# A change to a kernel

A Trainium2 kernel in raw Bass. Each change is traced through the code before it is run; then its result is given, and at the end why.

## The inputs

From the reference program:

~~~python
kernel_name = 'mk_audio_tower_d1_tok_audfeat512_r4_9cf363'
~~~

The reference program's inputs, by name, type and shape:

~~~text
x: float32 [64, 750, 2]
L0_tok_W: float32 [256, 128]
L0_tok_b: float32 [128]
L0_tok_gamma: float32 [128]
L0_tok_beta: float32 [128]
L0_attn_in_proj_w: float32 [384, 128]
L0_attn_in_proj_b: float32 [384]
L0_attn_out_proj_w: float32 [128, 128]
L0_attn_out_proj_b: float32 [128]
L0_attn_t: float32 [8]
L0_ffn_router_w: float32 [16, 128]
L0_ffn_gate_w: float32 [16, 128, 256]
L0_ffn_up_w: float32 [16, 128, 256]
L0_ffn_down_w: float32 [16, 256, 128]
~~~

## The kernel

This version passes the check below. Parts that the changes do not touch are left out, as marked.

~~~python
from contextlib import ExitStack
import numpy as np
import concourse.bass as bass
from concourse import mybir
F32 = mybir.dt.float32
U32 = mybir.dt.uint32
I32 = mybir.dt.int32
ALU = mybir.AluOpType
ACT = mybir.ActivationFunctionType
AX_X = mybir.AxisListType.X
P = 128
B = 64
S = 10
T = S // 2
D = 128
H = 8
DH = D // H
E = 16
F = 256
TOPK = 2
TOK = B * S
CHUNKS = S + 1
WROW = 2 * F + F
MAXB = TOK // P
NOV = (TOK * TOPK - E) // P
# ... lines 26 to 34 stand in the diff
FAR = -1e30
C_ID = 0
C_TRI = C_ID + P
C_ONE = C_TRI + P
# ... lines 39 to 47 stand in the diff
C_TOK = C_DST + TOPK * T
C_WQKV = C_TOK + T
C_WOUT = C_WQKV + 3 * D
C_WROUTE = C_WOUT + D
C_WBACK = C_WROUTE + E
C_BQKV = C_WBACK + D
C_END = C_BQKV + 3
def constants():
    p = np.arange(P)
    c = np.zeros((P, C_WQKV), np.float32)
    c[:, C_ID:C_ID + P] = np.eye(P)
    c[:, C_TRI:C_TRI + P] = p[:, None] < p[None, :]
    c[:, C_ONE:C_ONE + P] = 1.0
# ... lines 61 to 69 stand in the diff
    dst = TOPK * np.arange(T)[None, :] + np.arange(TOPK)[:, None]
    c[:, C_DST:C_TOK] = dst.reshape(1, -1) + TOPK * T * p[:, None]
    c[:, C_TOK:C_WQKV] = P * np.arange(T)[None, :] + p[:, None]
    return c
def audio_tower(nc, first, rows_d, gb, t_head, table, toks, expert_w, out):
    with ExitStack() as ctx:
        def sb(name, shape, dt=F32):
            return ctx.enter_context(nc.sbuf_tensor(name, shape, dt))
        def sem(name):
            return ctx.enter_context(nc.semaphore(name))
        ps = ctx.enter_context(nc.psum_tensor("ps", [P, 8, 512], F32))
        xw = sb("xw", [P, CHUNKS * B + 2 * D])
        xT = xw[:, 0:CHUNKS * B]
        tokW = xw[:, CHUNKS * B:].rearrange("p (c d) -> p c d", c=2)
        tokB = sb("tokB", [P, 2 * D])
# ... lines 85 to 123 stand in the diff
        oh = sb("oh", [P, T, TOPK, E])
        count0 = sb("count0", [1, E])
        chosen = sb("chosen", [1, E])
        gap = sb("gap", [P, T])
        ed = sb("ed", [P, T])
        ed1 = sb("ed1", [P, T])
# ... lines 130 to 139 left out
        eor = sb("eor", [1, NOV])
        eor2 = sb("eor2", [1, NOV])
# ... lines 142 to 150 stand in the diff
        ys = sb("ys", [P, SENT, D])
        yb = sb("yb", [P, T, TOPK, D])
        iota = sb("iota", [P, TOK + NEAR * P])
        comb = prod[:, 2:T, :].rearrange("p t c -> p (t c)")[:, 0:TAIL * TOK].rearrange("p (n c) -> p n c", n=TAIL)
        yt = sb("yt", [P, TAIL, D])
        acc = sb("acc", [P, T, D])
# ... lines 157 to 163 left out
        in_head = sem("in_head")
# ... lines 165 to 170 left out
        s_filled = sem("s_filled")
        dv = sem("dv")
# ... lines 173 to 183 left out
        q_ready = sem("q_ready")
        v_ps = sem("v_ps")
        v_ready = sem("v_ready")
        bias_ready = sem("bias_ready")
        prod_first = sem("prod_first")
        prod_ready = sem("prod_ready")
        sT_ps = sem("sT_ps")
        sT_ready = sem("sT_ready")
# ... lines 192 to 204 stand in the diff
        wrc_ps = sem("wrc_ps")
        wrc_ready = sem("wrc_ready")
        wor_ps = sem("wor_ps")
        wor_ready = sem("wor_ready")
        twin_ready = sem("twin_ready")
        w_ready = sem("w_ready")
# ... lines 211 to 213 left out
        rank_ps = sem("rank_ps")
        cnt_ps = sem("cnt_ps")
        slot_ready = sem("slot_ready")
# ... lines 217 to 220 left out
        xg_ps = sem("xg_ps")
# ... lines 222 to 227 left out
        xsT_ready = sem("xsT_ready")
# ... lines 229 to 242 left out
        ident = cst[:, C_ID:C_ID + P]
        outW = cst[:, C_WOUT:C_WOUT + D]
        routeW = cst[:, C_WROUTE:C_WROUTE + E]
        KEYS, VALUES, QUERIES = 0, 2, 6
# ... lines 247 to 253 stand in the diff
        HALVES = ((0, 3), (3, T))
        def products(engine, i, query, a=0, b=S):
# ... lines 256 to 262 left out
        def weighted_values(engine, i, weights):
            return engine.tensor_tensor(
                prodv[:, i % 3, :].rearrange("p (n d) -> p n d", d=DH),
                v[:, :].rearrange("p (n d) -> p n d", d=DH),
                weights.unsqueeze(2).broadcast_to([P, S * H, DH]), ALU.mult)
# ... lines 268 to 272 left out
        def stream_ps(t):
            return ps[:, HEADS[t % 2], P:P + D]
        def ranks_ps():
            return ps[:, ROUTE, 0:TOPK * E]
        def combined(t):
# ... lines 278 to 287 stand in the diff
            if e < NEAR:
                engine.wait_ge(meta_in, 16)
            else:
                engine.wait_ge(xs_in[e - NEAR], 16)
        block = ctx.enter_context(nc.Block())
# ... lines 293 to 299 stand in the diff
                         blank[:, :, :].rearrange("p r c -> p (r c)").unsqueeze(1)
                         .broadcast_to([P, ROWS // P // FILL, FILL * ROW])).then_inc(s_filled, 16)
# ... lines 302 to 304 left out
            sp.dma_start(iota[:, :], toks.partition_broadcast(P)).then_inc(in_toks, 16)
            sp.wait_ge(zeros_set, 1)
# ... lines 307 to 318 left out
            weights = sp.value_load(ctl[0:1, 1:2], min_val=0, max_val=E - 1) * WROW
# ... lines 320 to 326 left out
            with sp.If(n_over > 1):
                with sp.Fori(1, NOV) as i:
                    with sp.If(i < n_over):
                        row = sp.snap(sp.value_load(ctl[0:1, bass.ds(i + (1 + NOV), 1)],
                                                    min_val=0, max_val=ROWS // P - 1) * P)
                        weights = sp.snap(sp.value_load(ctl[0:1, bass.ds(i + 1, 1)],
# ... lines 333 to 342 left out
        def _(pool):
# ... lines 344 to 354 left out
            pool.wait_ge(h_ready, 2)
            nc.gpsimd.tensor_tensor(hb[:, :, :], h[:, :, :], gbo[:, 2, :].unsqueeze(1).broadcast_to([P, T, D]),
# ... lines 357 to 376 stand in the diff
                nc.gpsimd.indirect_dma_start(
                    out=ybuf, out_offset=bass.IndirectOffsetOnAxis(ap=xs[:, e, D:D + 1].bitcast(U32), axis=0),
                    in_=ys[:, e, :], in_offset=None, bounds_check=TOPK * TOK - 1,
                    oob_is_err=False).then_inc(y_out, 16)
        @block.scalar
        def _(act):
# ... lines 383 to 392 left out
            nc.scalar.copy(wrc[:, :], ps[:, IDLE, 2 * P:2 * P + E]).then_inc(wrc_ready, 1)
            act.wait_ge(wor_ps, 1)
            nc.scalar.copy(wor[:, :], ps[:, IDLE, 3 * P:3 * P + E]).then_inc(wor_ready, 1)
            for t in range(0, T, 2):
                act.wait_ge(xnT_ps, t + 1)
                nc.scalar.copy(*twice(t)).then_inc(xnT_even, 1)
            act.wait_ge(qk_ps, 1)
# ... lines 400 to 412 stand in the diff
            def take_heads(i):
                act.wait_ge(o_ps, i + 1)
                nc.scalar.activation(oT[:, i, :], ps[:, HEADS[i % 2], 0:P], ACT.Identity,
                                     bias=cst[:, C_BQKV + 2:C_BQKV + 3]).then_inc(oT_ready, 1)
            def take_residual():
# ... lines 418 to 484 stand in the diff
                    with act.If(i < n_over):
                        act.wait_ge(xsT_ps, i + (BLK - NEAR))
                        nc.scalar.copy(xsT[:, 0, :], ps[:, ROWS_T, 0:P]).then_inc(xsT_ready, 1)
# ... lines 488 to 494 left out
        def _(dve):
            count = [0]
            def mark(ins):
                count[0] += 1
                ins.then_inc(dv, 1)
                return count[0]
            def need(step):
                dve.wait_ge(dv, step)
# ... lines 503 to 548 left out
            normal(4, a1, b1)
            for t in range(1, T, 2):
# ... lines 551 to 567 stand in the diff
            dve.wait_ge(k_ready, 1)
            def multiply(i, a, b):
                products(nc.vector, i, ps[:, QUERIES, i * P:(i + 1) * P], a, b).then_inc(prod_first, 1)
            def minus_max(i):
                b = i % 2
                dve.wait_ge(scores_ps, i + 1)
                s = weights_of(i).rearrange("p (k h) -> p k h", h=H)
                need(mark(nc.vector.tensor_reduce(mx[:, b, :], s.rearrange("p k h -> p h k"), AX_X, ALU.max)))
                nc.vector.tensor_tensor(s, s, mx[:, b, :].unsqueeze(1).broadcast_to([P, S, H]),
                                        ALU.subtract).then_inc(sub_ready, 1)
            def softmax(i):
                b = i % 2
                dve.wait_ge(exp_ready, i + 1)
                s = weights_of(i).rearrange("p (k h) -> p k h", h=H)
# ... lines 582 to 588 stand in the diff
                    dve.wait_ge(o_ps, i - 2)
                weighted_values(nc.vector, i, weights_of(i)).then_inc(wv_ready, 1)
            def stream_stats(t):
                dve.wait_ge(a_ps, t + 1)
                need(mark(nc.vector.bn_stats(stats[:, t, :], stream_ps(t))))
                nc.vector.bn_aggr(mv[:, t, :], stats[:, t, :]).then_inc(stats_ready, 1)
            def route(i):
                dve.wait_ge(lg_ps, i + 1)
                lg = logits_ps(i)
                nc.vector.max(top[:, i, :], lg).then_inc(top_ready, 1)
                dve.wait_ge(top_ready, i + 1)
                need(mark(nc.vector.max_index(topi[:, i, :], top[:, i, :], lg)))
# ... lines 601 to 607 stand in the diff
                rank = ranks_ps().rearrange("p (j e) -> p j e", j=TOPK)
                need(mark(nc.vector.tensor_tensor(
                    spick[:, t, :, :, :], oh[:, t, :, :].unsqueeze(2).broadcast_to([P, TOPK, TOPK, E]),
                    rank.unsqueeze(1).broadcast_to([P, TOPK, TOPK, E]), ALU.mult)))
                with nc.allow_low_precision(reason="row numbers: whole, below 2**24, so exact in fp32 and uint32"):
                    nc.vector.tensor_reduce(slot[:, t, :], spick[:, t, :, :, :].rearrange("p j i e -> p j (i e)"),
                                            AX_X, ALU.add).then_inc(slot_ready, 1)
            def place(t):
                nc.vector.tensor_reduce(pose[:, t, :], spick[:, t, :, :, 0:NEAR].rearrange("p j i e -> p e (j i)"),
                                        AX_X, ALU.add).then_inc(pose_ready, 1)
            def near_slots(t, a=0, b=NEAR):
                dve.wait_ge(in_toks, 16)
                dve.wait_ge(pose_ready, t + 1)
                nc.vector.tensor_tensor(
                    near[:, t, a * P:b * P].rearrange("p (e s) -> p e s", s=P),
                    iota[:, TOK + a * P:TOK + b * P].rearrange("p (e s) -> p e s", s=P),
                    pose[:, t, a:b].unsqueeze(2).broadcast_to([P, b - a, P]), ALU.is_equal).then_inc(near_ready, 1)
            for i in range(ON_DVE):
                multiply(i, 0, S // 2)
# ... lines 627 to 668 stand in the diff
            dve.wait_ge(xg_ps, 1)
            nc.vector.tensor_copy(xsT[:, 0, :], near_rows(0, 1)).then_inc(xg_ready, 1)
            dve.wait_ge(xg_ps, 2)
            nc.vector.tensor_copy(xsT[:, 1:NEAR, :].rearrange("p e s -> p (e s)"),
# ... lines 673 to 680 stand in the diff
                                                  ALU.is_gt)))
                need(mark(nc.vector.tensor_reduce(nov[:, :], ovm[:, :, :], AX_X, ALU.add)))
# ... lines 683 to 702 left out
            def gated(b, e):
                dve.wait_ge(sg_ready, e + 1)
                nc.vector.tensor_tensor(hidT[:, b, :], sg[:, b, :], ps[:, GATE[b], F:2 * F],
                                        ALU.mult).then_inc(hid_ready, 1)
            def result(e):
                landed(dve, e)
                dve.wait_ge(y_ps, e + 1)
                nc.vector.tensor_scalar(ys[:, e, :], ps[:, RESULT[e % 2], 0:D], xs[:, e, D + 1:D + 2], None,
                                        ALU.mult).then_inc(y_ready, 1)
            def spread(n, e):
                nc.vector.tensor_scalar(comb[:, n, :], iota[:, 0:TOK], xs[:, e, D + 2:D + 3], xs[:, e, D + 1:D + 2],
                                        ALU.is_equal, ALU.mult).then_inc(comb_ready, 1)
            count_over()
            gated(0, 0)
# ... lines 717 to 730 stand in the diff
                    with dve.If(i < n_over):
                        gated(0, i + E)
                        dve.wait_ge(xs_over, i * 32)
# ... lines 734 to 744 stand in the diff
                nc.vector.tensor_tensor(fin[:, a:b, :], acc[:, a:b, :],
                                        ps[:, COMBINED[n], 0:(b - a) * D].rearrange("p (t d) -> p t d", d=D),
                                        ALU.add).then_inc(fin_ready, 1)
        @block.tensor
        def _(pe):
            mm = nc.tensor.matmul
# ... lines 751 to 758 left out
            for t in range(T):
                mm(ps[:, t, 0:D], ones[:, :], tokB[:, 0:D], start=True, stop=False)
                for c in range(2):
                    a = (2 * t + c) * B
                    last = mm(ps[:, t, 0:D], xT[:, a:a + P], tokW[:, c, :], start=False, stop=(c == 1))
# ... lines 764 to 786 left out
            for part, bank, n in ((1, KEYS, 8), (0, QUERIES, 2 * ON_DVE)):
                w = cst[:, C_WQKV + part * D:C_WQKV + (part + 1) * D]
                mm(ps[:, bank, 0:n * B], w, xnT[:, 0:n, 0, :], start=(part == 1), stop=True)
                mm(ps[:, bank + 1, 0:TOK - n * B], w, xnT[:, n:S, 0, :], start=(part == 1), stop=True).then_inc(qk_ps, 1)
            for k in range(S):
                last = values(k)
            last.then_inc(v_ps, 1)
# ... lines 794 to 817 stand in the diff
                pe.wait_ge(q_ready, 1)
                pe.wait_ge(hb_ready, 1)
                for t in range(4):
# ... lines 821 to 836 stand in the diff
                last.then_inc(o_ps, 1)
            def logits(i):
                mm(logits_ps(i), hbT[:, i, :], wrc[:, :], start=True, stop=False)
# ... lines 840 to 912 stand in the diff
                    last = mm(ps[:, GATE[b], c * P:(c + 1) * P], w[:, c * P:(c + 1) * P], xsT[:, r, :],
                              start=True, stop=True)
                last.then_inc(g_ps, 1)
            def down(b, r, w, e):
                pe.wait_ge(hid_ready, e + 1)
                for c in range(2):
                    last = mm(ps[:, RESULT[r], 0:D], hidT[:, b, c * P:(c + 1) * P],
                              w[:, 2 * F + c * D:2 * F + (c + 1) * D], start=(c == 0), stop=(c == 1))
                last.then_inc(y_ps, 1)
            def weights(e):
                return expW[:, e * WROW:(e + 1) * WROW] if e < E else expO[:, :]
            def block_gate_up(e):
                if e < NEAR:
                    pe.wait_ge(xg_ready, min(e, 1) + 1)
                else:
# ... lines 928 to 934 stand in the diff
                elif e >= 2:
                    pe.wait_ge(yt_ready, e - 1 - SENT)
                if e == 1:
                    pe.wait_ge(xg_ready, 2)
                down(e % 3, e % 2, weights(e), e)
            def rows_T(e):
                if e > NEAR:
# ... lines 942 to 965 stand in the diff
            with pe.If(n_over > 1):
                with pe.Fori(1, NOV) as i:
                    with pe.If(i < n_over):
                        pe.wait_ge(xs_over, i * 32)
                        nc.tensor.transpose(ps[:, ROWS_T, 0:P], xs[:, 0, 0:D], ident).then_inc(xsT_ps, 1)
                        pe.wait_ge(xsT_ready, i + (BLK - NEAR))
# ... lines 972 to 975 left out
def kernel(x, L0_tok_W, L0_tok_b, L0_tok_gamma, L0_tok_beta, L0_attn_in_proj_w, L0_attn_in_proj_b,
# ... lines 977 to 989 left out
    tok_w = _np.asarray(L0_tok_W).reshape(2, P, D).transpose(1, 0, 2).reshape(P, 2 * D)
    data = {
# ... lines 992 to 998 stand in the diff
        "toks": _np.concatenate([_np.arange(TOK), (_np.arange(NEAR)[:, None] * TOK + _np.arange(P)[None, :] + 1).ravel()]
                                ).astype(_np.float32),
# ... lines 1001 to 1004 left out
    for name in _ARGS:
        v = a(data[name])
        arrays[name + "_dram"] = v
        args.append(nc.dram_tensor(name + "_dram", v.shape, _mybir.dt.from_np(v.dtype), kind="ExternalInput").ap())
# ... lines 1009 to 1012 left out
~~~

## The check

Each version is built for the chip and then run in the instruction-level simulator with its race detector on. The run must end, and the outputs must be finite and agree with the reference within bounds. A version can fail by a data race, a semaphore race, a deadlock, NaN or inf, wrong values, a read of memory that it has not written, or a refusal by the build. The simulator fills memory that was never written with NaN and refuses most reads of bytes that still belong to an earlier tile.

## Change 1, to the kernel above

~~~diff
--- before.py
+++ after.py
@@ -26,9 +26,10 @@
 BLK = E + 1
 ROWS = E * TOK
 ROW = D + 3
-TAIL = 5
+TAIL = 4
 SENT = BLK - TAIL
-NEAR = 4
+NEAR = 3
+XBUF = 4
 FILL = 10
 EPS_TOK = 1e-3
 EPS_LN = 1e-5
@@ -39,9 +40,9 @@
 C_HEAD = C_ONE + P
 C_IOTA = C_HEAD + (2 * S - 1) * H
 C_EBASE = C_IOTA + E
-C_PAR = C_EBASE + TOPK * E
-C_DIST = C_PAR + P
-C_HALF = C_DIST + T * S
+C_REST = C_EBASE + TOPK * E
+C_DIST = C_REST + P
+C_HALF = C_DIST + T * 2
 C_THR = C_HALF + T
 C_BLK = C_THR + MAXB - 1
 C_DST = C_BLK + NOV
@@ -61,9 +62,8 @@
     c[:, C_HEAD + (S - 1) * H:C_HEAD + S * H] = (p[:, None] // DH == np.arange(H)[None, :]) * DH ** -0.5
     c[:, C_IOTA:C_IOTA + E] = np.arange(E)
     c[0, C_EBASE:C_EBASE + E] = np.arange(E) * TOK + 1
-    c[0:2, C_PAR:C_PAR + P] = np.arange(2)[:, None] == p[None, :] // B
-    q = 2 * np.arange(T)[None, :, None] + np.arange(2)[:, None, None]
-    c[0:2, C_DIST:C_DIST + T * S] = (-(q - np.arange(S)[None, None, :]) ** 2.0).reshape(2, T * S)
+    c[:, C_REST:C_REST + P] = p[:, None] >= p[None, :]
+    c[0:S * H, C_DIST:C_DIST + T * 2] = -(np.arange(T * 2)[None, :] - np.arange(S).repeat(H)[:, None]) ** 2.0
     c[:, C_HALF:C_HALF + T] = -0.5
     c[:, C_THR:C_THR + MAXB - 1] = P * np.arange(1, MAXB)
     c[:, C_BLK:C_BLK + NOV] = np.arange(NOV)
@@ -85,39 +85,41 @@
         ones = sb("ones", [P, P])
         zeros = sb("zeros", [P, P])
         gbo = sb("gbo", [P, 3, D])
-        headT = sb("headT", [2, H])
+        headT = sb("headT", [S * H, 1])
         cst = sb("cst", [P, C_END])
         expW = sb("expW", [P, E * WROW])
         stats = sb("stats", [P, T, 6])
         mv = sb("mv", [P, T, 2])
         mve = sb("mve", [P, T])
         rstd = sb("rstd", [P, T])
-        nmr = sb("nmr", [P, T])
+        nmr = sb("nmr", [P, 1])
         lnv = sb("lnv", [P, T])
-        negm = sb("negm", [P, T])
+        negm = sb("negm", [P, 1])
         eps = sb("eps", [P, 1])
         pg = sb("pg", [P, T, D])
         h = sb("h", [P, T, D])
         hb = sb("hb", [P, T, D])
         xn = sb("xn", [P, T, D])
         xnT = sb("xnT", [P, S, 2, B])
-        qT = sb("qT", [P, 2 * P])
+        qT = sb("qT", [P, 3 * P])
         hbT = sb("hbT", [P, T, P])
         rs = sb("rs", [P, E])
         wrc = sb("wrc", [P, E])
         wor = sb("wor", [P, E])
         kT = sb("kT", [P, TOK])
         actw = sb("actw", [1, 1])
-        sig = sb("sig", [2, 4, H])
-        bias = sb("bias", [2, T, S * H])
+        sig = sb("sig", [S * H, 4])
+        bias = sb("bias", [S * H, T * 2])
         prod = sb("prod", [P, T, S * P])
         sT = sb("sT", [S * H, T, P])
         mx = sb("mx", [P, 2, H])
         den = sb("den", [P, 2, H])
         rden = sb("rden", [P, 2, H])
+        pn = sb("pn", [P, 2, S * H])
         v = sb("v", [P, S * D])
         prodv = sb("prodv", [P, 3, S * D])
         oT = sb("oT", [P, T, P])
+        h2 = sb("h2", [P, T, D])
         pay = sb("pay", [P, TOPK, T, ROW])
         top = sb("top", [P, T, 8])
         topi = sb("topi", [P, T, 8], U32)
@@ -142,9 +144,9 @@
         ctl = sb("ctl", [1, 1 + 2 * NOV], I32)
         blank = sb("blank", [P, FILL, ROW])
         pose = sb("pose", [P, T, NEAR])
-        near = prod[:, 0:2, :].rearrange("p t c -> p (t c)").rearrange("p (t c) -> p t c", t=T)
+        near = prod[:, 0:2, :].rearrange("p t c -> p (t c)")[:, 0:T * NEAR * P].rearrange("p (t c) -> p t c", t=T)
         xs = sb("xs", [P, BLK, ROW])
-        xsT = sb("xsT", [P, NEAR, P])
+        xsT = sb("xsT", [P, XBUF, P])
         sg = sb("sg", [P, 3, F])
         hidT = sb("hidT", [P, 3, F])
         expO = sb("expO", [P, WROW])
@@ -192,13 +194,21 @@
         scores_ps = sem("scores_ps")
         sub_ready = sem("sub_ready")
         exp_ready = sem("exp_ready")
+        pn_ready = sem("pn_ready")
+        wv_pool = sem("wv_pool")
         wv_ready = sem("wv_ready")
         o_ps = sem("o_ps")
         oT_ready = sem("oT_ready")
         a_ps = sem("a_ps")
         al = sem("al")
+        last = sem("last")
         stats_ready = sem("stats_ready")
-        x2_ready = sem("x2_ready")
+        ln_ready = sem("ln_ready")
+        h2_ready = sem("h2_ready")
+        gap_ready = sem("gap_ready")
+        x2_pool = sem("x2_pool")
+        x2_last = sem("x2_last")
+        w1_made = sem("w1_made")
         hbT_ps = sem("hbT_ps")
         hbT_ready = sem("hbT_ready")
         rs_ready = sem("rs_ready")
@@ -247,7 +257,8 @@
         SCORES = (5, 0, 4, 3, 6)
         HEADS, ROUTE = (1, 7), 2
         IDLE = 5
-        ON_DVE = 3
+        ON_DVE = 2
+        ON_POOL = 2
         NEAR_ROWS = 5
         COMBINED = (0, 4)
         GATE, ROWS_T, RESULT = (3, 6, 7), 2, (1, 5)
@@ -278,10 +289,6 @@
             n = int(t >= HALVES[1][0])
             c = (t - HALVES[n][0]) * D
             return ps[:, COMBINED[n], c:c + D]
-        def base_matmuls(t):
-            nc.tensor.matmul(combined(t), ident, hb[:, t, :], start=t in (HALVES[0][0], HALVES[1][0]), stop=False,
-                             skip_group_check=True)
-            nc.tensor.matmul(combined(t), oT[:, t, :], outW, start=False, stop=True, skip_group_check=True)
         def near_rows(a, b):
             return ps[:, COMBINED[0], 3 * D:3 * D + P] if a == 0 else ps[:, NEAR_ROWS, a * P:b * P]
         def landed(engine, e):
@@ -293,7 +300,7 @@
         @block.sync
         def _(sp):
             sp.dma_start(xw[:, :], first).then_inc(in_first, 16)
-            sp.dma_start(headT[:, :], t_head.partition_broadcast(2)).then_inc(in_head, 16)
+            sp.dma_start(headT[:, :], t_head).then_inc(in_head, 16)
             sp.wait_ge(s_blank, 2)
             sp.wait_ge(in_table, 16)
             sp.dma_start(disp.rearrange("(p n r) c -> p n (r c)", p=P, r=FILL),
@@ -357,20 +364,45 @@
                                     ALU.add).then_inc(hb_ready, 1)
             pool.wait_ge(k_ready, 1)
             pool.wait_ge(q_ready, 1)
-            for i in range(ON_DVE, T):
+            def multiply(i):
                 products(nc.gpsimd, i, qT[:, (i - ON_DVE) * P:(i - ON_DVE + 1) * P]).then_inc(prod_ready, 1)
-            pool.wait_ge(s_filled, 16)
-            for t in range(T):
-                pool.wait_ge(x2_ready, t + 1)
-                nc.gpsimd.tensor_copy(pay[:, 1, t, 0:D], pay[:, 0, t, 0:D]).then_inc(twin_ready, 1)
+            def weigh(i):
+                pool.wait_ge(v_ready, 1)
+                pool.wait_ge(pn_ready, i + 1)
+                weighted_values(nc.gpsimd, i, pn[:, i, :]).then_inc(wv_pool, 1)
+            def normalised(t):
+                pool.wait_ge(ln_ready, t + 1)
+                pool.wait_ge(h2_ready, t + 1)
+                nc.gpsimd.tensor_scalar(pay[:, :, t, 0:D], h2[:, t, :].unsqueeze(1).broadcast_to([P, TOPK, D]),
+                                        mv[:, t, 0:1], rstd[:, t:t + 1], ALU.subtract, ALU.mult).then_inc(x2_pool, 1)
+            def twin(t):
+                pool.wait_ge(x2_last, 1)
+                nc.gpsimd.tensor_copy(pay[:, 1, t, 0:D], pay[:, 0, t, 0:D]).then_inc(x2_pool, 1)
+            def dispatch(t):
                 pool.wait_ge(w_ready, t + 1)
+                nc.gpsimd.tensor_tensor(pay[:, 1, t, D + 1:D + 2], ed[:, t:t + 1], pay[:, 0, t, D + 1:D + 2],
+                                        ALU.mult).then_inc(w1_made, 1)
                 pool.wait_ge(slot_ready, t + 1)
+                pool.wait_ge(x2_pool, t + 1)
                 for j in range(TOPK):
                     if j == 1:
-                        pool.wait_ge(twin_ready, t + 1)
+                        pool.wait_ge(w1_made, t + 1)
                     nc.gpsimd.indirect_dma_start(
                         out=sent, out_offset=bass.IndirectOffsetOnAxis(ap=slot[:, t, j:j + 1], axis=0),
                         in_=pay[:, j, t, :], in_offset=None).then_inc(s_disp, 16)
+            multiply(2)
+            multiply(3)
+            weigh(0)
+            weigh(1)
+            multiply(4)
+            normalised(0)
+            pool.wait_ge(s_filled, 16)
+            dispatch(0)
+            for t in range(1, T - 1):
+                normalised(t)
+                dispatch(t)
+            twin(T - 1)
+            dispatch(T - 1)
             pool.wait_ge(y_clear, 16)
             for e in range(SENT):
                 pool.wait_ge(y_ready, e + 1)
@@ -400,13 +432,17 @@
             nc.scalar.activation(kT[:, :], ps[:, KEYS:KEYS + 2, :].rearrange("p a b -> p (a b)")[:, 0:TOK],
                                  ACT.Identity, bias=cst[:, C_BQKV + 1:C_BQKV + 2]).then_inc(k_ready, 1)
             act.wait_ge(qk_ps, 2)
-            nc.scalar.copy(qT[:, :], ps[:, QUERIES + 1, 0:2 * P]).then_inc(q_ready, 1)
+            nc.scalar.copy(qT[:, :], ps[:, QUERIES + 1, 0:3 * P]).then_inc(q_ready, 1)
             act.wait_ge(v_ps, 1)
             nc.scalar.copy(v[:, :], ps[:, VALUES:VALUES + 3, :].rearrange("p a b -> p (a b)")[:, 0:S * D]
                            ).then_inc(v_ready, 1)
             def take_scores(i):
                 act.wait_ge(sT_ps, i + 1)
-                nc.scalar.copy(sT[:, i, :], ps[0:S * H, SCORES[i], P:2 * P]).then_inc(sT_ready, 1)
+                if i == 0:
+                    act.wait_ge(bias_ready, 1)
+                for r in range(2):
+                    nc.scalar.activation(sT[:, i, r * B:(r + 1) * B], ps[0:S * H, SCORES[i], P + r * B:P + (r + 1) * B],
+                                         ACT.Identity, bias=bias[:, 2 * i + r:2 * i + r + 1]).then_inc(sT_ready, 1)
             def exponent(i):
                 act.wait_ge(sub_ready, i + 1)
                 nc.scalar.activation(weights_of(i), weights_of(i), ACT.Exp).then_inc(exp_ready, 1)
@@ -418,67 +454,87 @@
                 act.wait_ge(hbT_ps, 1)
                 nc.scalar.copy(hbT[:, 0:4, :].rearrange("p t b -> p (t b)"), ps[:, HEADS[0], :])
                 nc.scalar.copy(hbT[:, 4, :], ps[:, HEADS[1], 2 * P:3 * P]).then_inc(hbT_ready, 1)
-            def normalised(t):
+            def deviation(t):
                 act.wait_ge(stats_ready, t + 1)
                 nc.scalar.activation(lnv[:, t:t + 1], mv[:, t, 1:2], ACT.Ln, bias=eps[:, :]).then_inc(al, 1)
-                nc.scalar.activation(negm[:, t:t + 1], mv[:, t, 0:1], ACT.Copy, scale=-1.0)
-                act.wait_ge(al, 6 * t + 1)
-                nc.scalar.activation(rstd[:, t:t + 1], lnv[:, t:t + 1], ACT.Exp, scale=-0.5).then_inc(al, 1)
-                act.wait_ge(al, 6 * t + 2)
-                nc.scalar.activation(nmr[:, t:t + 1], negm[:, t:t + 1], ACT.Copy,
-                                     scale=rstd[:, t:t + 1]).then_inc(al, 1)
+                act.wait_ge(al, 3 * t + 1)
+                nc.scalar.activation(rstd[:, t:t + 1], lnv[:, t:t + 1], ACT.Exp, scale=-0.5).then_inc(ln_ready, 1)
+            def residual(t):
+                act.wait_ge(a_ps, t + 1)
+                nc.scalar.copy(h2[:, t, :], stream_ps(t)).then_inc(h2_ready, 1)
+            def shares(t):
+                act.wait_ge(gap_ready, t + 1)
+                act.wait_ge(ln_ready, t + 1)
                 nc.scalar.activation(ed[:, t:t + 1], gap[:, t:t + 1], ACT.Exp,
                                      scale=rstd[:, t:t + 1]).then_inc(al, 1)
-                act.wait_ge(al, 6 * t + 3)
+                act.wait_ge(al, 3 * t + 2)
+                nc.scalar.activation(ed1[:, t:t + 1], ed[:, t:t + 1], ACT.Ln, bias=ones[:, 0:1]).then_inc(al, 1)
+                act.wait_ge(al, 3 * t + 3)
+                nc.scalar.activation(pay[:, 0, t, D + 1:D + 2], ed1[:, t:t + 1], ACT.Exp, scale=-1.0).then_inc(w_ready, 1)
+            def last_normalised(t):
+                nc.scalar.activation(negm[:, :], mv[:, t, 0:1], ACT.Copy, scale=-1.0).then_inc(last, 1)
+                act.wait_ge(ln_ready, t + 1)
+                act.wait_ge(last, 1)
+                nc.scalar.activation(nmr[:, :], negm[:, :], ACT.Copy, scale=rstd[:, t:t + 1]).then_inc(last, 1)
+                act.wait_ge(last, 2)
                 nc.scalar.activation(pay[:, 0, t, 0:D], stream_ps(t), ACT.Identity,
-                                     bias=nmr[:, t:t + 1], scale=rstd[:, t:t + 1]).then_inc(x2_ready, 1)
-                act.wait_ge(al, 6 * t + 4)
-                nc.scalar.activation(ed1[:, t:t + 1], ed[:, t:t + 1], ACT.Ln, bias=ones[:, 0:1]).then_inc(al, 1)
-                act.wait_ge(al, 6 * t + 5)
-                nc.scalar.activation(pay[:, 0, t, D + 1:D + 2], ed1[:, t:t + 1], ACT.Exp, scale=-1.0).then_inc(al, 1)
-                act.wait_ge(al, 6 * t + 6)
-                nc.scalar.activation(pay[:, 1, t, D + 1:D + 2], ed[:, t:t + 1], ACT.Copy,
-                                     scale=pay[:, 0, t, D + 1:D + 2]).then_inc(w_ready, 1)
+                                     bias=nmr[:, :], scale=rstd[:, t:t + 1]).then_inc(x2_last, 1)
             take_scores(0)
             exponent(0)
             take_scores(1)
-            take_residual()
             exponent(1)
             take_scores(2)
+            take_residual()
             exponent(2)
             take_heads(0)
             take_scores(3)
-            normalised(0)
+            exponent(3)
             take_heads(1)
-            exponent(3)
+            deviation(0)
+            residual(0)
+            shares(0)
+            deviation(1)
+            shares(1)
+            residual(1)
             take_scores(4)
-            normalised(1)
             take_heads(2)
             exponent(4)
-            normalised(2)
+            deviation(2)
+            residual(2)
+            shares(2)
             take_heads(3)
-            normalised(3)
+            residual(3)
+            deviation(3)
             take_heads(4)
-            normalised(4)
+            shares(3)
+            residual(4)
+            deviation(4)
+            last_normalised(4)
+            shares(4)
             nc.scalar.activation(actw[:, :], ones[0:1, 0:1], ACT.Silu)
             def take_rows(e):
                 act.wait_ge(xsT_ps, e - NEAR + 1)
-                nc.scalar.copy(xsT[:, e % NEAR, :], ps[:, ROWS_T, 0:P]).then_inc(xsT_ready, 1)
+                nc.scalar.copy(xsT[:, e % XBUF, :], ps[:, ROWS_T, 0:P]).then_inc(xsT_ready, 1)
             def silu(b, e):
                 act.wait_ge(g_ps, e + 1)
                 nc.scalar.activation(sg[:, b, :], ps[:, GATE[b], 0:F], ACT.Silu).then_inc(sg_ready, 1)
             def take_result(b, n, e):
                 act.wait_ge(y_ps, e + 1)
                 nc.scalar.copy(yt[:, n, :], ps[:, RESULT[b], 0:D]).then_inc(yt_ready, 1)
-            for e in range(2):
+            for e in range(NEAR):
                 silu(e, e)
-            for e in range(BLK):
+            take_rows(NEAR)
+            take_rows(NEAR + 1)
+            silu(0, NEAR)
+            take_rows(NEAR + 2)
+            silu(1, NEAR + 1)
+            for e in range(NEAR, BLK):
+                if e >= SENT:
+                    take_result(e % 2, e - SENT, e)
+                if e + 3 < BLK:
+                    take_rows(e + 3)
                 if e + 2 < BLK:
                     silu((e + 2) % 3, e + 2)
-                if e >= SENT:
-                    take_result(e % 2, e - SENT, e)
-                if e + NEAR < BLK:
-                    take_rows(e + NEAR)
             n_over = act.value_load(ctl[0:1, 0:1], min_val=0, max_val=NOV)
             with act.If(n_over > 1):
                 with act.Fori(1, NOV) as i:
@@ -551,17 +607,14 @@
                 dve.wait_ge(xnT_ps, t + 1)
                 nc.vector.tensor_copy(*twice(t)).then_inc(xnT_odd, 1)
             dve.wait_ge(in_head, 16)
-            need(mark(nc.vector.tensor_tensor(sig[:, 0, :], headT[:, :], headT[:, :], ALU.mult)))
-            need(mark(nc.vector.scalar_tensor_tensor(sig[:, 1, :], sig[:, 0, :], 2.0, sig[:, 0, :],
+            need(mark(nc.vector.tensor_tensor(sig[:, 0:1], headT[:, :], headT[:, :], ALU.mult)))
+            need(mark(nc.vector.scalar_tensor_tensor(sig[:, 1:2], sig[:, 0:1], 2.0, sig[:, 0:1],
                                                      ALU.mult, ALU.mult)))
-            need(mark(nc.vector.tensor_scalar(sig[:, 2, :], sig[:, 1, :], 1e-37, None, ALU.max)))
-            need(mark(nc.vector.reciprocal(sig[:, 3, :], sig[:, 2, :])))
+            need(mark(nc.vector.tensor_scalar(sig[:, 2:3], sig[:, 1:2], 1e-37, None, ALU.max)))
+            need(mark(nc.vector.reciprocal(sig[:, 3:4], sig[:, 2:3])))
             dve.wait_ge(in_table, 16)
-            need(mark(nc.vector.tensor_tensor(
-                bias[:, :, :].rearrange("r t (k h) -> r (t k) h", h=H),
-                cst[0:2, C_DIST:C_DIST + T * S].unsqueeze(2).broadcast_to([2, T * S, H]),
-                sig[:, 3, :].unsqueeze(1).broadcast_to([2, T * S, H]), ALU.mult)))
-            nc.vector.tensor_scalar(bias[:, :, :], bias[:, :, :], FAR, None, ALU.max).then_inc(bias_ready, 1)
+            nc.vector.tensor_scalar(bias[:, :], cst[0:S * H, C_DIST:C_DIST + T * 2], sig[:, 3:4], FAR,
+                                    ALU.mult, ALU.max).then_inc(bias_ready, 1)
             nc.vector.tensor_copy(pay[:, :, :, D].bitcast(U32), cst[:, C_DST:C_TOK].rearrange("p (j t) -> p j t", j=TOPK))
             nc.vector.tensor_copy(pay[:, :, :, D + 2], cst[:, C_TOK:C_WQKV].unsqueeze(1).broadcast_to([P, TOPK, T]))
             dve.wait_ge(qk_ps, 2)
@@ -582,7 +635,11 @@
                 need(mark(nc.vector.tensor_reduce(den[:, b, :], s.rearrange("p k h -> p h k"), AX_X, ALU.add)))
                 need(mark(nc.vector.reciprocal(rden[:, b, :], den[:, b, :])))
                 inverse = rden[:, b, :].unsqueeze(1).broadcast_to([P, S, H])
-                need(mark(nc.vector.tensor_tensor(s, s, inverse, ALU.mult)))
+                if i < ON_POOL:
+                    nc.vector.tensor_tensor(pn[:, i, :].rearrange("p (k h) -> p k h", h=H), s, inverse,
+                                            ALU.mult).then_inc(pn_ready, 1)
+                else:
+                    need(mark(nc.vector.tensor_tensor(s, s, inverse, ALU.mult)))
             def weigh(i):
                 dve.wait_ge(v_ready, 1)
                 if i >= 3:
@@ -601,7 +658,9 @@
                 nc.vector.tensor_tensor(
                     oh[:, i, :, :], cst[:, C_IOTA:C_IOTA + E].unsqueeze(1).broadcast_to([P, TOPK, E]),
                     topi[:, i, 0:TOPK].unsqueeze(2).broadcast_to([P, TOPK, E]), ALU.is_equal).then_inc(oh_ready, 1)
-                nc.vector.tensor_tensor(gap[:, i:i + 1], top[:, i, 1:2], top[:, i, 0:1], ALU.subtract)
+            def gaps(i):
+                nc.vector.tensor_tensor(gap[:, i:i + 1], top[:, i, 1:2], top[:, i, 0:1],
+                                        ALU.subtract).then_inc(gap_ready, 1)
             def slots(t):
                 dve.wait_ge(oh_ready, t + 1)
                 dve.wait_ge(rank_ps, t + 1)
@@ -627,42 +686,45 @@
                 multiply(i, S // 2, S)
             minus_max(0)
             softmax(0)
-            weigh(0)
             minus_max(1)
             softmax(1)
-            weigh(1)
             minus_max(2)
             softmax(2)
             weigh(2)
             route(0)
+            minus_max(3)
             stream_stats(0)
-            minus_max(3)
+            gaps(0)
+            slots(0)
             softmax(3)
-            weigh(3)
             route(1)
             stream_stats(1)
-            slots(0)
+            slots(1)
+            gaps(1)
+            weigh(3)
             place(0)
-            near_slots(0)
+            place(1)
             minus_max(4)
-            softmax(4)
-            weigh(4)
             route(2)
             stream_stats(2)
-            slots(1)
-            place(1)
+            softmax(4)
+            gaps(2)
+            slots(2)
+            weigh(4)
+            stream_stats(3)
+            route(3)
+            gaps(3)
+            slots(3)
+            place(2)
+            stream_stats(4)
+            route(4)
+            near_slots(0)
+            slots(4)
+            gaps(4)
             near_slots(1)
-            route(3)
-            stream_stats(3)
-            slots(2)
-            place(2)
+            place(3)
             near_slots(2)
-            slots(3)
-            place(3)
             near_slots(3)
-            route(4)
-            stream_stats(4)
-            slots(4)
             place(4)
             near_slots(4, 0, 1)
             near_slots(4, 1, NEAR)
@@ -673,8 +735,8 @@
                                   near_rows(1, NEAR)).then_inc(xg_ready, 1)
             def count_over():
                 dve.wait_ge(cnt_ps, 1)
-                cnt = ps[0:1, ROUTE, P:P + TOPK * E]
-                need(mark(nc.vector.tensor_copy(count0[:, :], cnt[:, 0:E])))
+                cnt = ps[0:1, ROUTE, 0:TOPK * E]
+                need(mark(nc.vector.tensor_tensor(count0[:, :], cnt[:, 0:E], cst[0:1, C_EBASE:C_EBASE + E], ALU.subtract)))
                 need(mark(nc.vector.tensor_tensor(chosen[:, :], count0[:, :], cnt[:, E:TOPK * E], ALU.add)))
                 need(mark(nc.vector.tensor_tensor(ovm[:, :, :], chosen[:, :].unsqueeze(2).broadcast_to([1, E, MAXB - 1]),
                                                   cst[0:1, C_THR:C_BLK].unsqueeze(1).broadcast_to([1, E, MAXB - 1]),
@@ -717,14 +779,19 @@
             owners()
             gated(1, 1)
             over_rows()
-            for e in range(BLK):
+            gated(2, 2)
+            for e in range(NEAR):
+                result(e)
+            gated(0, NEAR)
+            gated(1, NEAR + 1)
+            for e in range(NEAR, BLK):
+                if e < SENT:
+                    result(e)
                 if e + 2 < BLK:
                     gated((e + 2) % 3, e + 2)
-                if e < SENT:
-                    result(e)
-                if 0 <= e - 5 < TAIL:
-                    landed(dve, SENT + e - 5)
-                    spread(e - 5, SENT + e - 5)
+                if 0 <= e - 6 < TAIL:
+                    landed(dve, SENT + e - 6)
+                    spread(e - 6, SENT + e - 6)
             n_over = dve.value_load(ctl[0:1, 0:1], min_val=0, max_val=NOV)
             with dve.If(n_over > 1):
                 with dve.Fori(1, NOV) as i:
@@ -734,11 +801,12 @@
                         spread(0, 0)
                         dve.wait_ge(comb_ps, 2 * i + 2 * TAIL)
                         nc.vector.tensor_copy(ctl[0:1, 1:2], ctl[0:1, 1:2])
+            dve.wait_ge(h2_ready, T)
             added = []
             for n, (a, b) in enumerate(HALVES):
                 dve.wait_ge(yb_in[n], 16)
-                added.append(mark(nc.vector.tensor_tensor(acc[:, a:b, :], yb[:, a:b, 0, :], yb[:, a:b, 1, :],
-                                                          ALU.add)))
+                need(mark(nc.vector.tensor_tensor(acc[:, a:b, :], yb[:, a:b, 0, :], yb[:, a:b, 1, :], ALU.add)))
+                added.append(mark(nc.vector.tensor_tensor(acc[:, a:b, :], acc[:, a:b, :], h2[:, a:b, :], ALU.add)))
             for n, (a, b) in enumerate(HALVES):
                 dve.wait_ge(comb_ps, 2 * (TAIL - 1) + n + 1)
                 need(added[n])
@@ -794,24 +862,22 @@
             def scores(i, first=0, end=S):
                 o = ps[0:S * H, SCORES[i], P:2 * P]
                 if first == 0:
-                    if i == 0:
-                        pe.wait_ge(bias_ready, 1)
                     if i == 1:
                         pe.wait_ge(k_ready, 1)
                     if i == 2:
                         pe.wait_ge(v_ready, 1)
-                    mm(o, bias[:, i, :], cst[0:2, C_PAR:C_PAR + P], start=True, stop=False)
                     if i >= ON_DVE:
                         pe.wait_ge(prod_ready, i - ON_DVE + 1)
                 for k in range(first, end):
                     if i < ON_DVE and k % (S // 2) == 0:
                         pe.wait_ge(prod_first, 2 * i + k // (S // 2) + 1)
                     w = C_HEAD + (S - 1 - k) * H
-                    last = mm(o, cst[:, w:w + S * H], prod[:, i, k * P:(k + 1) * P], start=False, stop=(k == S - 1))
+                    last = mm(o, cst[:, w:w + S * H], prod[:, i, k * P:(k + 1) * P],
+                              start=(k == 0), stop=(k == S - 1))
                 if end == S:
                     last.then_inc(sT_ps, 1)
             def scores_T(i):
-                pe.wait_ge(sT_ready, i + 1)
+                pe.wait_ge(sT_ready, 2 * i + 2)
                 nc.tensor.transpose(ps[:, SCORES[i], 0:S * H], sT[:, i, :],
                                     cst[0:S * H, C_ID:C_ID + S * H]).then_inc(scores_ps, 1)
             def residual_T():
@@ -821,16 +887,23 @@
                     nc.tensor.transpose(ps[:, HEADS[0], t * P:(t + 1) * P], hb[:, t, :], ident)
                 nc.tensor.transpose(ps[:, HEADS[1], 2 * P:3 * P], hb[:, 4, :], ident).then_inc(hbT_ps, 1)
             def gather(t, a, b):
-                pe.wait_ge(x2_ready, t + 1)
+                if t < T - 1:
+                    pe.wait_ge(x2_pool, t + 1)
+                else:
+                    pe.wait_ge(x2_last, 1)
                 pe.wait_ge(near_ready, t + 1 + int(t == T - 1 and a > 0))
                 return mm(near_rows(a, b), pay[:, 0, t, 0:D], near[:, t, a * P:b * P],
-                          start=(t == 0 and a > 0), stop=(t == T - 1), skip_group_check=True)
+                          start=(t == 0), stop=(t == T - 1))
             def sum_keys(i):
-                pe.wait_ge(wv_ready, i + 1)
+                if i < ON_POOL:
+                    pe.wait_ge(wv_pool, i + 1)
+                else:
+                    pe.wait_ge(wv_ready, i - ON_POOL + 1)
                 if i < 2:
                     pe.wait_ge(hbT_ready, 1)
                 else:
-                    pe.wait_ge(x2_ready, i - 1)
+                    pe.wait_ge(h2_ready, i - 1)
+                    pe.wait_ge(stats_ready, i - 1)
                 for k in range(S):
                     last = mm(ps[:, HEADS[i % 2], 0:P], prodv[:, i % 3, k * P:(k + 1) * P], ident,
                               is_transpose=True, start=(k == 0), stop=(k == S - 1))
@@ -840,73 +913,67 @@
                 pe.wait_ge(oT_ready, i + 1)
                 mm(logits_ps(i), oT[:, i, :], wor[:, :], start=False, stop=True).then_inc(lg_ps, 1)
             def project(i):
+                pe.wait_ge(oT_ready, i + 1)
                 mm(stream_ps(i), ident, hb[:, i, :], start=True, stop=False)
                 mm(stream_ps(i), oT[:, i, :], outW, start=False, stop=True).then_inc(a_ps, 1)
             def ranks(i):
-                if i >= 1:
-                    pe.wait_ge(slot_ready, i)
-                mm(ranks_ps(), cst[:, C_ONE:C_ONE + P], cst[:, C_EBASE:C_EBASE + TOPK * E], start=True, stop=False)
-                for t in range(i):
-                    mm(ranks_ps(), cst[:, C_ONE:C_ONE + P], oh[:, t, :, :].rearrange("p j e -> p (j e)"),
-                       start=False, stop=False)
+                if i == 0:
+                    mm(ranks_ps(), cst[:, C_ONE:C_ONE + P], cst[:, C_EBASE:C_EBASE + TOPK * E], start=True, stop=True)
                 pe.wait_ge(oh_ready, i + 1)
                 mm(ranks_ps(), cst[:, C_TRI:C_TRI + P], oh[:, i, :, :].rearrange("p j e -> p (j e)"),
-                   start=False, stop=True).then_inc(rank_ps, 1)
+                   start=False, stop=True, skip_group_check=True).then_inc(rank_ps, 1)
+            def counts(i):
+                pe.wait_ge(slot_ready, i + 1)
+                return mm(ranks_ps(), cst[:, C_REST:C_REST + P], oh[:, i, :, :].rearrange("p j e -> p (j e)"),
+                          start=False, stop=True, skip_group_check=True)
             scores(0)
-            scores(1, 0, 2)
+            scores(1, 0, 5)
             scores_T(0)
-            scores(1, 2, S)
+            scores(1, 5, S)
+            scores(2, 0, 5)
+            scores_T(1)
+            scores(2, 5, S)
             residual_T()
-            scores(2, 0, 2)
-            scores_T(1)
-            scores(2, 2, S)
-            scores(3, 0, 2)
             scores_T(2)
-            scores(3, 2, 6)
+            scores(3, 0, 5)
             sum_keys(0)
-            scores(3, 6, S)
+            scores(3, 5, S)
             logits(0)
             project(0)
-            scores(4, 0, 2)
             scores_T(3)
             sum_keys(1)
-            scores(4, 2, 6)
+            ranks(0)
+            project(1)
             logits(1)
-            project(1)
-            ranks(0)
-            scores(4, 6, S)
+            counts(0)
+            scores(4, 0, 5)
+            ranks(1)
+            scores(4, 5, S)
             sum_keys(2)
             scores_T(4)
+            counts(1)
             logits(2)
             project(2)
-            ranks(1)
             sum_keys(3)
+            ranks(2)
             logits(3)
             project(3)
-            ranks(2)
-            for t in range(*HALVES[0]):
-                base_matmuls(t)
+            counts(2)
+            sum_keys(4)
+            ranks(3)
+            project(4)
+            counts(3)
+            logits(4)
+            ranks(4)
             gather(0, 0, 1)
             gather(0, 1, NEAR)
-            sum_keys(4)
-            ranks(3)
-            logits(4)
-            project(4)
-            gather(1, 0, 1)
-            gather(1, 1, NEAR)
-            gather(2, 0, 1)
-            gather(2, 1, NEAR)
-            ranks(4)
-            for t in range(*HALVES[1]):
-                base_matmuls(t)
-            gather(3, 0, 1)
-            gather(3, 1, NEAR)
-            gather(4, 0, 1).then_inc(xg_ps, 1)
-            gather(4, 1, NEAR).then_inc(xg_ps, 1)
-            for t in range(T):
-                last = mm(ps[:, ROUTE, P:P + TOPK * E], cst[:, C_ONE:C_ONE + P],
-                          oh[:, t, :, :].rearrange("p j e -> p (j e)"), start=(t == 0), stop=(t == T - 1))
-            last.then_inc(cnt_ps, 1)
+            counts(4).then_inc(cnt_ps, 1)
+            for t in range(1, T):
+                last = gather(t, 0, 1)
+                if t == T - 1:
+                    last.then_inc(xg_ps, 1)
+                last = gather(t, 1, NEAR)
+            last.then_inc(xg_ps, 1)
             pe.wait_ge(in_expert, 16 * 4)
             def gate_up(b, r, w):
                 for c in range(4):
@@ -928,7 +995,7 @@
                     pe.wait_ge(xsT_ready, e - NEAR + 1)
                 if e == E:
                     pe.wait_ge(over_in, 16)
-                gate_up(e % 3, e % NEAR, weights(e))
+                gate_up(e % 3, e % XBUF, weights(e))
             def block_down(e):
                 if 2 <= e < SENT + 2:
                     pe.wait_ge(y_ready, e - 1)
@@ -942,24 +1009,33 @@
                     pe.wait_ge(xsT_ready, e - NEAR)
                 landed(pe, e)
                 nc.tensor.transpose(ps[:, ROWS_T, 0:P], xs[:, e, 0:D], ident).then_inc(xsT_ps, 1)
-            def combine(n, made):
+            def combine(n, made, first=False):
                 pe.wait_ge(yt_ready, made)
                 pe.wait_ge(comb_ready, made)
                 for t in range(T):
-                    last = mm(combined(t), comb[:, n, t * P:(t + 1) * P], yt[:, n, :], start=False,
+                    last = mm(combined(t), comb[:, n, t * P:(t + 1) * P], yt[:, n, :],
+                              start=first and t in (HALVES[0][0], HALVES[1][0]),
                               stop=True, skip_group_check=True)
                     if t + 1 in (HALVES[0][1], HALVES[1][1]):
                         last.then_inc(comb_ps, 1)
-            block_gate_up(0)
-            block_gate_up(1)
-            for e in range(BLK):
+            for e in range(NEAR):
+                block_gate_up(e)
+            block_down(0)
+            block_down(1)
+            rows_T(NEAR)
+            block_down(2)
+            rows_T(NEAR + 1)
+            block_gate_up(NEAR)
+            rows_T(NEAR + 2)
+            block_gate_up(NEAR + 1)
+            for e in range(NEAR, BLK):
+                block_down(e)
+                if e + 3 < BLK:
+                    rows_T(e + 3)
                 if e + 2 < BLK:
                     block_gate_up(e + 2)
-                block_down(e)
-                if e + NEAR < BLK:
-                    rows_T(e + NEAR)
                 if e - 1 >= SENT:
-                    combine(e - 1 - SENT, e - SENT)
+                    combine(e - 1 - SENT, e - SENT, e - 1 == SENT)
             combine(TAIL - 1, TAIL)
             pe.wait_ge(ctl_ready, 1)
             n_over = pe.value_load(ctl[0:1, 0:1], min_val=0, max_val=NOV)
@@ -992,7 +1068,7 @@
         "first": _np.concatenate([x_t, tok_w], axis=1),
         "rows": _np.concatenate([_np.asarray(L0_tok_b), inb[:D]]).reshape(1, 2 * D),
         "gb": _np.concatenate([_np.asarray(v) for v in (L0_tok_gamma, L0_tok_beta, L0_attn_out_proj_b)]),
-        "t_head": _np.asarray(L0_attn_t),
+        "t_head": _np.tile(_np.asarray(L0_attn_t), S).reshape(S * H, 1),
         "table": _np.concatenate([constants(), _np.asarray(L0_attn_in_proj_w).T, _np.asarray(L0_attn_out_proj_w).T,
                                   _np.asarray(L0_ffn_router_w).T, _np.asarray(L0_attn_out_proj_w),
                                   inb.reshape(3, D).T], axis=1),
~~~

### Trace

1. Hunks in order.
- Constants: TAIL 5→4 (SENT 12→13), NEAR 4→3, XBUF=4. C_PAR becomes C_REST, and C_DIST shrinks to 10 columns on 80 partitions.
- Buffers: headT [80,1], nmr/negm [P,1], qT 3·P, sig [80,4], bias [80,10], new pn and h2; near resized; xsT now sized by XBUF, still 4 slots.
- Semaphores: pn_ready, wv_pool, last, ln_ready, h2_ready, gap_ready, x2_pool, x2_last, w1_made; x2_ready removed.
- ON_DVE 3→2, ON_POOL=2, base_matmuls removed, headT DMA changed.
- Pool: weighs 0 and 1, normalises tiles 0–3, makes the second weight.
- ACT: bias added in take_scores; LayerNorm split up; expert loop reordered.
- DVE: bias, pn, gaps, phase order, count_over, expert loop, h2 added at the end.
- PE: scores without the bias matmul, running ranks in bank 2, gathers, expert loop, combine with `first`.
- Host: t_head tiled.

2. Bias. Score partition is k·8+h. `np.arange(S).repeat(H)` gives k and `np.tile(..., S)` gives h. `bias[:, 2 * i + r...]` is query 2i+r for columns r·64..r·64+63, the same parity split as the removed C_PAR. The fused multiply then max FAR also turns an overflow to -inf into -1e30. `sig[:, 3:4]` is waited for by `need(mark(...))`; ACT waits `bias_ready`. Two increments per tile against `2 * i + 2` give 2, 4, ..., 10. Closed.

3. Does removing the PE wait on bias_ready expose bank 5, which held wrc/wor? scores(0) waits prod_first; DVE issued that after `dve.wait_ge(k_ready, 1)`, and ACT made kT after the wrc/wor copies on its FIFO queue. Closed.

4. Queries. n = 2·ON_DVE = 4 blocks: bank 6 holds 256 columns for tiles 0 and 1, bank 7 holds 384 for tiles 2–4. `qT` copies 3·P. scores(4) in bank 6 comes after the prod_first waits of tiles 0 and 1. Banks 2–4 were copied before v_ready, which scores(2) waits for. `start=(k == 0)` is reached once per tile, and split groups continue with start False. Scores of different tiles sit in different banks.

5. Weighted values. DVE writes pn[:,0] and pn[:,1]; Pool waits `pn_ready` i+1, so no PSUM operand reaches Pool. wv_pool reaches 1, 2; wv_ready counts 1, 2, 3 for tiles 2, 3, 4, matching `i - ON_POOL + 1`. prodv slot 0 is reused by tile 3 after o_ps 1, slot 1 by tile 4 after o_ps 2. logits_ps and weights_of lie in left-out lines.

6. Running ranks. ranks(0) starts bank 2 with the expert bases; C_TRI adds p<q, C_REST adds p>=q, so both together add the whole tile. After counts(4) columns 0:32 hold bases plus totals, and count_over subtracts C_EBASE from the first 16. All are whole numbers below 2^24. counts(t) waits slot_ready t+1, so DVE has finished reading. Does another start in bank 2 clear the bits? The Trainium skill's PSUM page says `first_mm` clears the whole bank in the written quadrants. Among printed writers only VALUES (earlier) and ROWS_T (later) use it. If logits_ps were in bank 2, logits(1) after ranks(0) would break the sum. Its definition is left out. The old order let route(1) read logits while PE wrote ranks(0), which would be an unordered access to one bank if they shared it; that points to another bank, without proving it.

7. rows_T(3) overwrites bank 2 columns 0:128. Has count_over read them? block_down(0) precedes it and waits hid_ready 1 from gated(0, 0), which follows count_over() on DVE. Closed.

8. Deadlock walk.
- PE scores_T(0) needs take_scores(0); scores_T(2) needs take_scores(2), placed before take_residual.
- sum_keys(0) needs Pool multiply(2), multiply(3), weigh(0); multiply(4) follows weigh(1) and is wanted only at scores(4).
- DVE slots(0) needs ranks(0), whose own wait is oh_ready 1; project(1) needs take_heads(1), after exponent(3), whose sub_ready 4 follows scores_T(3).
- slots(1) needs ranks(1), after scores(4,0,5). ACT take_scores(4) follows shares(1), whose gap_ready 2 follows slots(1); no cycle, as ranks(1) precedes the end of scores(4).
- minus_max(4) and softmax(4) precede gaps(2), and exponent(4) precedes shares(2).
- slots(2) needs ranks(2), after sum_keys(3), which needs weigh(3), issued earlier. slots(4) follows near_slots(0) and needs ranks(4), before any gather. No cycle.

9. ACT counts. al: deviation 1, shares 2–3, then 4, 5–6, 7, 8–9, 10, 11–12, 13, 14–15, fitting 3t+1..3t+3. `last` goes 1, 2, with both waits. ln_ready and gap_ready rise in tile order.

10. HEADS banks. sum_keys(i) for i>=2 waits h2_ready and stats_ready i-1, and project(i) waits oT_ready i+1, so PE never writes under a reader. Two readers: residual(0), (1), (2) follow their deviation, hence stats. But `residual(3)` precedes `deviation(3)`, waiting only a_ps 4, while stream_stats(3) also reads bank 7 on DVE; residual(4) does the same in bank 1. Both only read, so no byte is in doubt. The PSUM page says the chip raises PSUM_COLLISION for ScalarE and VectorE reading one bank × quadrant, read against read included. As a data race of values it does not exist; as a bank conflict it does, if the detector counts two reads. This stays open.

11. Pool payload. normalised computes (h2-mean)*rstd after ln_ready and h2_ready. twin makes x2_pool 5. ed is complete before w_ready; the j=1 DMA waits w1_made. pay columns D and D+2 come from DVE long before slot_ready. gather(4) waits x2_last.

12. Near rows. 5·3·128 = 1920 columns fit prod 0:2 (2560); scores 0 and 1 have finished. gather starts bank 0 columns 384:512 and bank 5 columns 128:384 once at t=0, with no other group printed there between the first gather and the last. near_ready 1..4, 5, 6 match the waits. comb needs 4·640 = 2560 of 3840.

13. Expert loop. gate_up(3) reuses bank 3 after down(0), so after hid_ready 1; gate_up(4) after down(1); gate_up(5) after down(2). Bank 7 at gate_up(2) is safe because gather(3) waited x2_pool 4, which needs h2_ready 4 and ln_ready 4. xsT slot for rows 4 is 0, after gate_up(0); generally rows e+3 take slot (e-1)%4, already consumed. ACT order rows 3, 4, silu 3, rows 5, silu 4 follows PE. down(14) waits y_ready 13; down(15) and down(16) wait yt_ready 1, 2. The overflow offset BLK-NEAR = 14 equals rows 3..16.

14. Combine. combine(0) runs at e=14 with start at t=0 (bank 0) and t=3 (bank 4); t=1, 2, 4 find cleared bits and overwrite. comb_ps ends at 8, and DVE waits 7, 8. The residual comes from h2 after `dve.wait_ge(h2_ready, T)`, with need between the in-place adds.

15. Weighing. No certain fault appears. The riskiest new access is counts/ranks accumulating across iterations in bank 2; `pe.wait_ge(slot_ready, i + 1)` orders it, and its bits hold unless unseen logits_ps shares the bank. Next is the read-read overlap of residual(3) and residual(4) with stream_stats. The forecast is a pass, with a bank conflict as the main alternative.

Verdict before the run: it passes the check (chance of passing: 70 in 100).

### Result

The version failed with a data race.

~~~text
PsumBankConflict: PSUM bank conflict (core 0): Activation READ(ps) and the earlier DVE READ(ps) both use PSUM bank 7, partitions 0-31, and nothing orders them: the earlier instruction is DVE instruction #112 and engine Activation is only synchronized with DVE instructions through #108.
Prior Instruction I-801 : DVE BNStats wait:S[a_ps]>=4 out=[dt.float32@stats_set+18:[[30, 128], [1, 6]]] in=[dt.float32@ps_set+3712:[[4096, 128], [1, 128]]]  update:S[dv]++1
Current Instruction I-448 : ACT TensorCopy wait:S[a_ps]>=4 out=[dt.float32@h2_set+384:[[640, 128], [1, 128]]] in=[dt.float32@ps_set+3712:[[4096, 128], [1, 128]]]  update:S[h2_ready]++1
~~~

## Trying a fix

Step 10 found this fault: I-448 is the copy in `residual(3)` and I-801 the `bn_stats` in `stream_stats(3)`, both released by a_ps 4 on bank 7, with Activation synchronized only through DVE #108. The same slip stands at `residual(4)` in bank 1.

~~~diff
--- before.py
+++ after.py
@@ -504,10 +504,10 @@
             shares(2)
             take_heads(3)
+            deviation(3)
             residual(3)
-            deviation(3)
             take_heads(4)
             shares(3)
+            deviation(4)
             residual(4)
-            deviation(4)
             last_normalised(4)
             shares(4)
~~~

Each `deviation` waits `stats_ready` t + 1, which follows the finished `bn_stats`, so both copies now come after the DVE read. The al counts keep their order. No cycle appears: `stream_stats(3)` needs neither h2_ready 4 nor later ACT work, and `stream_stats(4)` needs only h2_ready 3 through `sum_keys(4)`. The main remaining risk is a second conflict that the first one hid, likely around the unseen bank of `logits_ps`. Chance of passing: 80 in 100.

The patched version passed the check.

The pass confirms that the two swaps order the reads; the patched version was not run on a chip. No run tested either swap alone. They give up letting `residual(3)` and `residual(4)` run ahead of the statistics; in the changed version `residual(0)` to `residual(2)` already stand behind their `deviation`. The forecast's "needs only h2_ready 3" is false: `stream_stats(4)` also needs `oT_ready` 5 through `project(4)`, and `take_heads(4)` stands behind `residual(3)`.

## Why change 1 failed

The Trainium skill's "PSUM — Partial Sum Buffer" decides the case: ScalarE and VectorE reads in one bank and quadrant at once raise PSUM_COLLISION, and the readers mostly get wrong data. A run on a chip would meet this if the two reads overlap in time. The wait on `a_ps` that both share orders each reader after the matmul, but not one reader against the other. Before the change, `normalised(t)` on ScalarE waited for `stats_ready` before it read the stream.

The trace in hindsight. Step 10 reached the pair exactly and also named tile 4. The error was in the weighing. "Both only read, so no byte is in doubt" and "As a data race of values it does not exist" contradict the PSUM page that the step cites, since colliding readers there mostly get wrong data. The step then left open whether the detector counts two reads; the message shows that it does, and the result files this bank conflict as a data race.

Step 15 wrote "No certain fault appears" and ranked the ranks in bank 2 above it. The missing order was already proved by the printed waits: on ScalarE no wait on `stats_ready` for tile 3 stands before `residual(3)`, and `stream_stats(3)` waits for nothing that ScalarE signals from `residual(3)` on. Step 6 is also wrong that only VALUES and ROWS_T are printed writers of bank 2: the token matmuls `mm(ps[:, t, 0:D], ...)` write it at t = 2. They come before the ranks, so they do not clear the running sum.

To carry over. When a change adds or moves an access to PSUM, look, for every tile, for a wait or a chain of waits that orders it against each access of another engine to the same bank and quadrant. A wait on the matmul that two readers share does not order them against each other, and a ScalarE read against a VectorE read counts as a conflict.
